# A change to a kernel

A Trainium2 kernel in raw Bass. Each change is traced through the code before it is run; then its result is given, and at the end why.

## The inputs

From the reference program:

~~~python
kernel_name = 'mk_seq_preln_d2_jaxref_r8_991cf0'
~~~

The reference program's inputs, by name, type and shape:

~~~text
L0_attn_x: float32 [1, 2048, 128]
L0_attn_in_proj_w: float32 [128, 512]
L0_attn_conv_w: float32 [256, 1, 4]
L0_attn_conv_b: float32 [256]
L0_attn_x_proj_w: float32 [256, 33]
L0_attn_dt_w: float32 [1, 256]
L0_attn_dt_b: float32 [256]
L0_attn_A_log: float32 [256, 16]
L0_attn_D_param: float32 [256]
L0_attn_out_proj_w: float32 [256, 128]
L0_ffn_shared_w1: float32 [512, 128]
L0_ffn_shared_w2: float32 [128, 512]
L0_ffn_experts_w1: float32 [8, 512, 128]
L0_ffn_experts_w2: float32 [8, 128, 512]
L0_ffn_gate_w: float32 [8, 128]
L1_attn_Wq_w: float32 [128, 128]
L1_attn_Wq_b: float32 [128]
L1_attn_Wk_w: float32 [128, 128]
L1_attn_Wk_b: float32 [128]
L1_attn_Wv_w: float32 [128, 128]
L1_attn_Wv_b: float32 [128]
L1_attn_convq_w: float32 [128, 128, 3]
L1_attn_convq_b: float32 [128]
L1_attn_convk_w: float32 [128, 128, 3]
L1_attn_convk_b: float32 [128]
L1_attn_qproj_w: float32 [128, 256]
L1_attn_qproj_b: float32 [128]
L1_attn_kproj_w: float32 [128, 256]
L1_attn_kproj_b: float32 [128]
L1_attn_tau1_w: float32 [256, 1, 3]
L1_attn_tau1_b: float32 [256]
L1_attn_tau2_w: float32 [16, 256, 1]
L1_attn_tau2_b: float32 [16]
L1_attn_del1_w: float32 [256, 1, 3]
L1_attn_del1_b: float32 [256]
L1_attn_del2_w: float32 [16, 256, 1]
L1_attn_del2_b: float32 [16]
L1_attn_out_w: float32 [128, 128]
L1_attn_out_b: float32 [128]
L1_ffn_W1: float32 [8, 128, 512]
L1_ffn_b1: float32 [8, 512]
L1_ffn_W2: float32 [8, 512, 128]
L1_ffn_b2: float32 [8, 128]
~~~

## The kernel

This version passes the check below. Parts that the changes do not touch are left out, as marked.

~~~python
from contextlib import ExitStack
import concourse.bass as bass
import numpy as np
from concourse import mybir
ALU = mybir.AluOpType
ACT = mybir.ActivationFunctionType
AX = mybir.AxisListType
F32 = mybir.dt.float32
BF16 = mybir.dt.bfloat16
T = 2048
NB = T // 128
NH = 16
# ... lines 13 to 49 left out
def scan_order(p):
# ... lines 51 to 97 left out
            drain(pgen)
            pgen = None
    drain(sgen)
    p["collect"](3)
    for step, _ in enumerate(chain(p["epilog"](3), both(p["gates"](3), p["ffn"](3)))):
        if step in (1, 2, 10, 13):
            pull(K0)
        elif step == 8:
            drain(p["tside"](0))
        elif step >= 16:
            lgen = pull(lgen)
        if step in EARLY_STEPS:
            p["early"](EARLY_STEPS.index(step))
    drain(lgen)
    p["third"]("gelu")
    m = Slots()
    def firsts(*units):
        for u in units:
            p["first"](u, m.take())
    def ahead(*units):
        for j in units:
            p["ahead"](j, m.take())
    L = p["later"](3)
    pull(L)
    p["third"]("conv")
    drain(L)
    for stage in ("conv", "taps", "gelu", "evac", "gate"):
        p["keys"](stage)
    p["third"]("gate")
    p["third"]("values")
    for stage in ("parts", "out", "delta", "rest"):
        p["keys"](stage)
    drain(p["tside"](3))
    p["third"]("sums")
    firsts(0, 1)
    p["queries"]("conv")
    firsts(2, 3, 4, 5)
    p["queries"]("values")
    p["queries"]("gelu")
    firsts(6, 7, 8, 9)
    p["queries"]("gate0")
    firsts(10, 11)
    p["queries"]("gate1")
    firsts(12, 13, 14)
    ahead(0)
    p["turned"]()
    ahead(*range(1, AHEAD))
def made_beside(p, K0):
    Q, tau = p["qside"](0), p["tside"](1)
    yield from beside(K0, some(Q, 4))
    yield from beside(tau, Q)
    yield from beside(p["kside"](1), p["later"](2))
    yield from beside(p["kside"](2), chain(p["qside"](1), p["tside"](2)))
def some(gen, n):
    for _ in range(n):
        next(gen)
        yield
def beside(a, b):
    while a is not None or b is not None:
        a, b = pull(a), pull(b)
        if a is not None or b is not None:
            yield
def both(a, b):
    while a is not None:
        a = pull(a)
        next(b)
        yield
    yield from b
def late(tc):
    return 2 if tc < 3 else 0
def ready(tc):
    return 0 if tc < 3 else 2
def nothing(*_):
    pass
PROLOG, NORM, EPILOG, GATES, FFN, COMBINE, KSIDE, TSIDE, QSIDE = 42, 5, 10, 5, 41, 12, 8, 2, 7
IDLE = dict(prolog=lambda tc: idle(PROLOG), epilog=lambda tc: idle(EPILOG + ready(tc)),
            gates=lambda tc: idle(GATES + 2 * late(tc) - late(tc) // 2),
            ffn=lambda tc: idle(FFN), later=lambda tc: idle(NORM), combine=lambda: idle(COMBINE), start=nothing,
            kside=lambda c: idle(KSIDE), tside=lambda c: idle(TSIDE), qside=lambda c: idle(QSIDE), early=nothing, first=nothing, ahead=nothing, turned=nothing, keys=nothing, queries=nothing, third=nothing,
            rows=nothing, mulW=nothing, mulB=nothing, scanX=nothing, scanP=nothing, mulC=nothing, clamp=nothing,
# ... lines 178 to 183 stand in the diff
SORTED_TOKENS, LATE_TOKENS = 12, 4
SORTED, LATE = 2 * SORTED_TOKENS + 7, 2 * LATE_TOKENS + 7
UNITS, LAG_SORTED, RING, AHEAD_PICK = SORTED + LATE, 2, 6, 4
ROW = 129
EARLY_STEPS = range(29, 47)
EARLY = len(EARLY_STEPS)
AHEAD = 4
LAST_FIRST = 32 - EARLY
FIRST = LAST_FIRST + 1 + AHEAD
def early_unit(u):
    return u // 2 % 4, u % 2, u // 8
def first_unit(u):
    u += EARLY
    return u // 2 % 4, u % 2, u // 8
def max_unit(j):
    return j // 2 % 4, j % 2, j // 8
class Slots:
    def __init__(self):
        self.used = 0
    def take(self, n=1):
        self.used += n
        return self.used - n
ATT_IDLE = {name: lambda *_: None for name in (
    "maxima", "finish", "score", "pv", "evac", "turn", "heads", "project", "choose", "weights", "halved", "last", "blank", "ranks",
    "places", "scatter", "stage", "column", "pick", "sorted_up", "sorted_down", "sorted_out", "late_norm", "late_ranks",
    "late_places", "late_scatter", "late_stage", "late_column", "gather", "added", "total")}
def attention_order(p):
    exps, maxs = Slots(), Slots()
    maxs.take(FIRST)
    unit = dict(max=AHEAD, pv=0)
    done = {}
    p["finish"](0, exps.take())
    p["last"]()
    def next_max():
        if unit["max"] < (NG - 1) * HALVES:
            G, j = 1 + unit["max"] // HALVES, unit["max"] % HALVES
            unit["max"] += 1
            p["maxima"](G, j, maxs.take())
    def next_unit(u):
        if u < UNITS:
            p["sorted_up"](u, exps.take())
        if LAG_SORTED <= u < UNITS + LAG_SORTED:
            p["sorted_down"](u - LAG_SORTED)
        if 2 <= u < UNITS - AHEAD_PICK:
# ... lines 228 to 233 stand in the diff
            p["evac"](G)
        elif u == 1:
            p["turn"](G, maxs.take())
        elif u == 2:
            p["heads"](3, maxs.take())
        elif u == 4:
            p["project"](3, maxs.take())
        elif u == 5:
            p["late_norm"]()
        elif u == 6:
            p["choose"](3)
        elif u == 9:
# ... lines 246 to 257 stand in the diff
            p["added"]((u - 39) // 2)
    def next_pv(G, h):
        behind = 2 if h < 2 or h >= 20 else 3 if h >= 12 else 4
        while unit["pv"] <= HALVES * G + h - behind:
            last, x = divmod(unit["pv"], HALVES)
            p["pv"](last, x // 2, x % 2, done[unit["pv"] // 2])
            unit["pv"] += 1
    def after(G, h):
        q, last = G // 4, G % 4 == 3
        if G < 0:
            return
        if h == 1:
            p["evac"](G)
        elif h == 3:
            p["turn"](G, maxs.take())
        elif last and h == 5:
            p["heads"](q, maxs.take())
        elif last and h == 7:
            p["project"](q, maxs.take())
        elif last and h == 12:
            p["choose"](q)
        elif q == 2 and last and h == 16:
            p["ranks"](maxs.take())
        elif G == 12 and h == 2:
            p["places"]()
        elif G == 12 and h % 2 == 0 and h >= 8:
            p["scatter"](0, h // 2 - 4)
        elif G == 13 and h % 2 == 0 and h < 24:
            p["scatter"](1, h // 2)
        elif 4 <= G < 10 and h == 9:
            p["blank"](G - 4)
    for G in range(NG):
        if G < 4:
            p["weights"](2 * G)
            p["weights"](2 * G + 1)
        if G == 4:
            p["halved"]()
        for h in range(HALVES):
            t = HALVES * G + h
            p["score"](G, h // 2, h % 2, exps.take(2))
            done[t // 2] = exps.used
            next_max()
            if unit["max"] < t + 1 + LEAD_MAXIMA:
                next_max()
            if unit["max"] % HALVES == 2 and 0 < unit["max"] < (NG - 1) * HALVES:
                p["finish"](unit["max"] // HALVES, exps.take())
            elif t == (NG - 1) * HALVES - LEAD_MAXIMA + 1:
                p["finish"](NG - 1, exps.take())
            next_pv(G, h)
            after(G - 1, h)
            if G == 14 and h in (27, 30):
                p["stage"](h // 3 - 9)
            elif G == 15 and h % 3 == 2 and h < 25:
                p["column"](h // 3, maxs.take())
                if h < 18:
                    p["stage"](h // 3 + 2)
            elif G == 15 and h in (25, 27, 28):
                p["pick"]((25, 27, 28).index(h))
    for x in (3, 4, 5):
        p["pick"](x)
    next_pv(NG, 0)
    next_pv(NG, 1)
    for u in range(UNITS + LAG_SORTED + 1):
        closing(u)
        next_unit(u)
    p["total"]()
def build(nc, A, out):
    with ExitStack() as ctx:
        S = Signals(nc, ctx)
        def sb(name, shape, dt=F32, stack=ctx):
            return stack.enter_context(nc.sbuf_tensor(name, shape, dt))
        PS = ctx.enter_context(nc.psum_tensor("PS", [128, 8, 512], F32))
        def bank(i):
            return PS[:, i, :]
        x_tok = sb("x_tok", [128, NB, 128])
        xnT = sb("xnT", [128, T + 2])
        XN = xnT[:, 1:T + 1]
        ident = sb("ident", [128, 128])
        cst = sb("cst", [128, 6])
        st6 = sb("st6", [128, NB, 6])
# ... lines 338 to 422 left out
        with ExitStack() as ph:
# ... lines 424 to 434 left out
            xn3 = [sa(f"xn3{r}", [128, LATE_TOKENS, ROW]) for r in range(2)]
# ... lines 436 to 455 left out
            YC = aa[:, 3900:4924].rearrange("p (r b d) -> p r b d", r=2, b=LATE_TOKENS)
# ... lines 457 to 483 left out
            late_sort = sort_tiles("C", LATE_TOKENS, LATE)
# ... lines 485 to 519 left out
        def rows_of(q, r):
            a = 128 * SORTED_TOKENS * r + 512 * q if q < 3 else 2 * 128 * SORTED_TOKENS + 128 * LATE_TOKENS * r
# ... lines 522 to 576 left out
        def tensor_program(e):
# ... lines 578 to 1018 left out
            def late_ranks(m):
                w.wait_ge(S("one_hot"), 4)
                ranked(m, late_sort["OH"], LATE_TOKENS)
# ... lines 1022 to 1030 left out
            def late_column(i, m):
# ... lines 1032 to 1056 left out
            attention_order(ATT_IDLE | dict(maxima=maxima, finish=finish, score=score, pv=pv, turn=turn,
                                            heads=heads, project=project, ranks=ranks, late_ranks=late_ranks,
                                            column=column, late_column=late_column, sorted_up=sorted_up,
                                            sorted_down=sorted_down))
        def scalar_program(e):
# ... lines 1062 to 1335 left out
            def late_norm():
                w.wait_ge(S("h_xn"), 12 + LATE_TOKENS)
                e.activation(xn3[1][:, :, 0:128], xn3[0][:, :, 0:128], ACT.Copy).then_inc(S("h_xn"), 1)
            def late_column(i, m):
# ... lines 1340 to 1359 left out
            attention_order(ATT_IDLE | dict(finish=finish, last=last, score=score, evac=evac, turn=turn, heads=heads, ranks=ranks,
                                            late_norm=late_norm, late_column=late_column, sorted_up=sorted_up,
                                            total=total))
        def vector_program(e):
# ... lines 1364 to 1764 left out
            def late_norm():
# ... lines 1766 to 1769 left out
                for b in range(LATE_TOKENS):
                    e.tensor_scalar(xn3[0][:, b, 0:128], x_tok[:, 12 + b, :], mv[:, 12 + b, 0:1],
                                    rstd[:, 12 + b:13 + b], ALU.subtract, ALU.mult).then_inc(S("h_xn"), 1)
            def choose(q):
# ... lines 1774 to 1778 left out
                w.wait_ge(S("h_xn"), 12 + LATE_TOKENS)
# ... lines 1780 to 1794 left out
                e.tensor_tensor(late_sort["OH"][:, 0:LATE_TOKENS, :], eA[:, :, :], tr.unsqueeze(2).to_broadcast([128, 4, 8]),
                                ALU.is_equal).then_inc(S("one_hot"), 1)
            def late_ranks(m):
                w.wait_ge(S("m_full"), m + 1)
                e.tensor_copy(late_sort["RK"].rearrange("p b x -> p (b x)"),
                              max_banks(m)[:, 0, 0:8 * LATE_TOKENS + 8]).then_inc(freed(m)[0], 1)
                w.wait_ge(*freed(m))
            late_sorting = sort_places(e, w, S("late_place"), 6, late_sort, LATE_TOKENS, LATE, SORTED)
# ... lines 1803 to 1813 left out
            def late_column(i, m):
# ... lines 1815 to 1856 left out
            attention_order(ATT_IDLE | dict(maxima=maxima, finish=finish, turn=turn,
                                            project=project, late_norm=late_norm, choose=choose, late_ranks=late_ranks,
                                            late_places=late_places, column=column, late_column=late_column, pick=pick,
                                            score=score, sorted_down=sorted_down, added=added, total=total))
        def gpsimd_program(e):
# ... lines 1862 to 2054 left out
            def turn(G, m):
# ... lines 2056 to 2068 left out
                e.memset(late_sort["OH"][:, LATE_TOKENS, :], 0.0).then_inc(S("tabled"), 1)
# ... lines 2070 to 2080 left out
                for r in range(2):
                    e.tensor_scalar(xn3[r][:, :, 128], ids[:, 0:LATE_TOKENS],
                                    float(2 * 128 * SORTED_TOKENS + 128 * LATE_TOKENS * r), None, ALU.add).then_inc(
# ... lines 2084 to 2158 left out
            def late_scatter(i):
                r, b = divmod(i, LATE_TOKENS)
                w.wait_ge(S("late_place"), 6 + PLACED)
                w.wait_ge(S("h_xn"), 12 + LATE_TOKENS + 1)
# ... lines 2163 to 2173 left out
            attention_order(ATT_IDLE | dict(finish=finish, last=last, turn=turn, project=project, halved=halved, choose=choose, ranks=ranks,
                                            places=places, scatter=scatter, late_scatter=late_scatter,
                                            score=score, sorted_out=sorted_out))
        def sync_program(e):
# ... lines 2178 to 2361 left out
            def late_stage():
                w.wait_ge(S("d_xs"), 32 * SORTED_TOKENS + 32 * LATE_TOKENS)
# ... lines 2364 to 2379 left out
            attention_order(ATT_IDLE | dict(finish=finish, last=last, weights=weights, halved=halved, blank=blank, stage=stage,
                                            late_stage=late_stage, gather=gather, added=added, total=total))
# ... lines 2382 to 2444 left out
~~~

## The check

Each version is built for the chip and then run in the instruction-level simulator with its race detector on. The run must end, and the outputs must be finite and agree with the reference within bounds. A version can fail by a data race, a semaphore race, a deadlock, NaN or inf, wrong values, a read of memory that it has not written, or a refusal by the build. The simulator fills memory that was never written with NaN and refuses most reads of bytes that still belong to an earlier tile.

## Change 1, to the kernel above

~~~diff
--- before.py
+++ after.py
@@ -178,6 +178,7 @@
             collect=nothing, sums=nothing)
 HALVES = 32
 LEAD_MAXIMA = 10
+SPREAD = 15
 LAG = 3
 WARM = 14
 BOTH = 16
@@ -228,6 +229,10 @@
             p["pick"](u + AHEAD_PICK)
         if LAG_SORTED < u <= UNITS + LAG_SORTED:
             p["sorted_out"](u - LAG_SORTED - 1)
+        if 0 <= u - SPREAD < 2 * LATE_TOKENS:
+            p["late_scatter"](u - SPREAD)
+            if u - SPREAD == 2 * LATE_TOKENS - 1:
+                p["late_stage"]()
     def closing(u):
         G = NG - 1
         if u == 0:
@@ -246,12 +251,8 @@
             p["late_ranks"](maxs.take())
         elif 10 <= u < 15:
             p["late_places"](u - 10)
-            if u == 14:
-                for i in range(2 * LATE_TOKENS):
-                    p["late_scatter"](i)
-                p["late_stage"]()
-        elif u in (28, 32, 36, 40):
-            p["late_column"](u // 4 - 7, maxs.take())
+        elif u in (29, 33, 37, 41):
+            p["late_column"]((u - 29) // 4, maxs.take())
         elif u == SORTED + LAG_SORTED + 1:
             p["gather"]()
         elif u in (39, 41, 43):
~~~

### Trace

1. The hunks, in order.
   - Hunk 1 adds `SPREAD = 15`, a Python constant.
   - Hunk 2, in `next_unit`, issues `late_scatter(u - SPREAD)` one per unit, with `late_stage` after the last. It touches the gpsimd and sync queues, and `late_place`, `h_xn` and `d_xs`.
   - Hunk 3, in `closing`, removes the eight scatters and `late_stage` from u == 14. It also moves `late_column` from (28, 32, 36, 40) to (29, 33, 37, 41), with index `(u - 29) // 4` and slots from `maxs.take()`.

2. Ranges. SORTED = 2*12+7 = 31, LATE = 2*4+7 = 15, UNITS = 46 and LAG_SORTED = 2. The final loop runs u = 0..48, calling `closing(u)` and then `next_unit(u)`.

3. Scatter trips. At u = 15 the argument is 0, at u = 18 it is 3, and at u = 22 it is 7, where `u - SPREAD == 2 * LATE_TOKENS - 1` also calls `late_stage`. All eight are issued once, in the old order. The new `if` stands at function level, outside the guards before it, so none is dropped.

4. Do the scatters still follow their data? gpsimd waits on `S("late_place"), 6 + PLACED` and `S("h_xn"), 12 + LATE_TOKENS + 1`. The producers are `late_places(0..4)` at u = 10..14 and `late_norm` at u = 5. Each is issued earlier on its own engine than before relative to the scatter, and the waits are in the callee, so they move with it.

5. Does the interleaving with `sorted_out` on gpsimd make a cycle? At u = 15 gpsimd now runs `sorted_out(12)` before scatter 0. `sorted_out(12)` depends on sorted units up to 12, which come from the first 31 and not from the late tokens. Scatter 7 follows `sorted_out(19)`. `late_stage` at u = 22 waits for `32 * SORTED_TOKENS + 32 * LATE_TOKENS` = 512 on `d_xs`, that is 16 times the 24 + 8 scatters; all are issued by then. No cycle shows here.

6. Is staging still ahead of its readers? `pick(u + AHEAD_PICK)` first reaches late unit 31 at u = 27, five units after `late_stage`. `late_column(0)` at u = 29 precedes `sorted_up(31)` at u = 31. The sorted phase has 8 columns for 31 units, which suggests four units each; column 3 at u = 41 then serves units 43 to 45. That is in time. The body of `late_column` is left out.

7. Slots. `maxs.take()` is drawn inside the shared `attention_order`, so every engine gets the same numbers. Between u = 28 and 41 no other branch of `closing` takes a slot, so the four columns keep consecutive numbers.

8. Does any moved value meet another branch of the `elif` chain? The tail, in order, is `elif u in (29, 33, 37, 41)`, then `elif u == SORTED + LAG_SORTED + 1` (34, `gather`), then `elif u in (39, 41, 43)` with `p["added"]((u - 39) // 2)`. 34 is not in the first set. 41 is in both the first and third sets. Formerly 40 and 41 were distinct. Now u = 41 takes `late_column(3)` and the chain ends there.

9. Consequence. `added(0)` runs at u = 39 and `added(2)` at u = 43. `added(1)`, formerly at u = 41, is never called. The engines that register `added` are vector and sync, so both lose the same call, with its instructions and increments.

10. What is lost? `added` has three indices, follows `gather`, and runs on a compute engine and the DMA queue; `rows_of(q, r)` separates three quarters `q < 3` from the late one. So the call most plausibly finishes quarter 1 of the output. Its body and `total` are left out. Visible waits use absolute totals, such as `S("h_xn"), 12 + LATE_TOKENS + 1` and the 512 on `d_xs`. Under that convention `added(2)` on sync, or the closing wait in `total`, asks for a count that includes the missing increments and never gets it. If no such wait exists, quarter 1 would instead stay unwritten or unfinished.

11. Weighing. The scatter spread closes on its waits. The skipped `added(1)` is certain on every schedule, so a pass is very unlikely. The forecast is a hang on a semaphore short of its total; an unwritten output with NaN or wrong values is the alternative, since the deciding waits are not printed.

Verdict before the run: it deadlocks (chance of passing: 3 in 100).

### Result

The version deadlocked.

~~~text
DeadlockException: Deadlock detected!
simulate(): machine quiescent with 23 timeline(s) still parked — deadlock:
  Core 0: DVE waits for an instruction of its own.
  Core 0: DVE is stuck at I-15499 (TensorTensor, kernel.py:1850): added (Sem240) is 2 and must be >= 4. DVE I-15499 (TensorTensor, kernel.py:1850) would add 1, but DVE is stuck at it; 3 more instructions would add to it.
  Core 0: ACT is stuck at I-11300 (DMACopy, kernel.py:1350): d_ys3 (Sem210) is 160 and must be >= 240. PL I-17264 (DMACopy, kernel.py:2170) would add 16, but comes 1 instruction after I-17263, where PL is stuck; 4 more instructions would add to it.
  Core 0: PE is stuck at I-7577 (Matmult, kernel.py:1055): x_out (Sem183) is 41 and must be >= 42. DVE I-15504 (TensorScalarPtr, kernel.py:1843) would add 1, but comes 3 instructions after I-15499, where DVE is stuck; 4 more instructions would add to it.
  Core 0: PL is stuck
~~~

## Trying a fix

Steps 8 and 9 name it: `late_column(3)` shadows `added(1)` at u = 41. DVE, at kernel.py:1850, holds `added` at 2 and needs 4, so `added(2)` likely lacks the skipped call's two increments. Testing `added` separately restores them after the column.

~~~diff
--- before.py
+++ after.py
@@ -256,5 +256,5 @@
         elif u == SORTED + LAG_SORTED + 1:
             p["gather"]()
-        elif u in (39, 41, 43):
+        if u in (39, 41, 43):
             p["added"]((u - 39) // 2)
     def next_pv(G, h):
~~~

All three `added` calls are issued again, and the column still precedes `added(1)`, as it did when they stood at 40 and 41. At 39 and 43 nothing changes, and the spread scatters and shifted columns stay. PE and ACT got past column 3 before they stuck, which favours the shifted columns. The remaining risk is a race or a second wait in left-out bodies, hidden behind the hang, from the later columns or the spread scatters. Chance of passing: 88 in 100.

The patched version passed the check.

The pass confirms that `added(1)` was the missing call and that no second fault hid behind the hang; the patched version was not run on a chip. It cures the fault by restoring the call, keeps every line of the change's intent and gives up no overlap. That one call supplies two increments rests on a left-out body. Trip 42 for `added(1)` would also be free, since (42 - 39) // 2 is 1, but was not tried.

## Why change 1 failed

The rule comes from the code: in one `elif` chain the first matching branch wins, so two branches that must both run need disjoint sets or separate tests. Before the change, 28, 32, 36, 40 were disjoint from 39, 41, 43. A chip would hang too (not run): the Trainium skill's page on debugging hangs lists unsatisfiable semaphore waits as a cause.

The trace in hindsight. The forecast of a hang was right. Step 8 decided it, and step 9 drew the loss of the call. The counts recompute: 46 units, u = 0..48, 512 on `d_xs`, scatters at u = 15..22, columns at 29 to 41.

Step 10 rested on left-out bodies and guessed that the starved wait would be "`added(2)` on sync, or the closing wait in `total`". The message puts DVE itself in a wait on `added`, and the `x_out` count places that in `added(2)`: with five increments left of 46 units, `sorted_down(41)` is the next, and it is due in `next_unit(43)`, after `closing(43)`. "Quarter 1 of the output" stays unproved, and step 6's four units per column was inferred.

The result settles step 10's doubt between a hang and an unwritten output. The patched version keeps the scatter spread and all four column trips, so steps 3 to 6 hold in the simulator, column 3 at u = 41 included.

To carry over. When a trip number is moved in a schedule written as one `elif` chain, compare the new numbers with every other branch's set: a shared value silently drops the later branch's call on all engines, along with its semaphore increments.
